# A change to a kernel

A Trainium2 kernel in raw Bass. Each change is traced through the code before it is run; then its result is given, and at the end why.

## The inputs

From the reference program:

~~~python
kernel_name = 'mk_gnn_preln_d4_gnn_r32_72e0b2'
~~~

The reference program's inputs, by name, type and shape:

~~~text
x: float32 [3125, 128]
src: int32 [53125]
dst: int32 [53125]
edge_attr_64: float32 [53125, 64]
edge_type_20: int32 [53125]
edge_weight: float32 [53125]
L0_gnn_W1: float32 [192, 128]
L0_gnn_b1: float32 [128]
L0_gnn_W2: float32 [128, 128]
L0_gnn_b2: float32 [128]
L0_gnn_U1: float32 [256, 128]
L0_gnn_c1: float32 [128]
L0_gnn_U2: float32 [128, 128]
L0_gnn_c2: float32 [128]
L1_gnn_W: float32 [128, 128]
L1_gnn_b: float32 [128]
L1_gnn_bn_gamma: float32 [128]
L1_gnn_bn_beta: float32 [128]
L1_gnn_ln_gamma: float32 [128]
L1_gnn_ln_beta: float32 [128]
L2_gnn_relation_embed: float32 [20, 128]
L3_gnn_qkv_w: float32 [384, 128]
L3_gnn_qkv_b: float32 [384]
L3_gnn_out_w: float32 [128, 128]
L3_gnn_out_b: float32 [128]
~~~

## The kernel

This version passes the check below. Parts that the changes do not touch are left out, as marked.

~~~python
from contextlib import ExitStack, contextmanager
# ... lines 2 to 7 stand in the diff
AX = mybir.AxisListType
P = 128
BIG = 1.0e30
PART = 2
PARTS = 4
PITCH = 136
ROW = 68
def program(nc, x_in, src, dst, attr, etype, eweight, W1, b1, W2, b2, U1, c1, U2, c2, gW, gb, bn_g, bn_b,
            ln_g, ln_b, rel, qkv_w, qkv_b, out_w, out_b, out):
    N, D = x_in.shape
    E, A = attr.shape
    NREL = rel.shape[0]
    WN = 125
    NW = N // WN
    EJ = E // WN
    HEADS = 8
    HD = D // HEADS
    PER_TURN = PART * PARTS
    T = -(-((E + NW * (P - 1)) // P) // PER_TURN) * PER_TURN
    TURNS = T // PER_TURN
    NQ = T // PART
# ... lines 29 to 32 left out
    tables = [nc.dram_tensor(f"table{i}", (N, D), F32, kind="Internal").ap() for i in range(7)]
    tab_p, tab_h, tab_x0, tab_x1, tab_x2, tab_k, tab_v = tables
    by_window = lambda ap: ap.rearrange("(w p) d -> p w d", p=WN)
    by_lane = lambda ap: ap.rearrange("(l t) c -> l t c", l=P)
    outer = ExitStack()
    def keep(name, shape, dt=F32):
        return outer.enter_context(nc.sbuf_tensor(name, shape, dt))
    @contextmanager
    def stage(title):
        snap = nc.snapshot_sems()
        ctx = ExitStack()
        with ctx:
            def sb(name, shape, dt=F32):
                return ctx.enter_context(nc.sbuf_tensor(f"{title}_{name}", shape, dt))
            yield sb, lambda name: nc.alloc_semaphore(f"{title}_{name}")
# ... lines 48 to 65 stand in the diff
        def __call__(self, ins):
            self.n += 1
            ins.then_inc(self.sem, 1)
            self.eng.wait_ge(self.sem, self.n)
    with outer:
        PS = outer.enter_context(nc.psum_tensor("PS", [P, 8 * 512], F32))
        def bank(b, parts, cols, at=0):
# ... lines 73 to 76 left out
        H = keep("H", [WN, NW, D])
        acc = keep("acc", [WN, 2, NW * PITCH])
        accw = [acc[:, k, :].rearrange("p (w c) -> p w c", c=PITCH) for k in range(2)]
# ... lines 80 to 85 stand in the diff
        dmeta = keep("dmeta", [P, T + PER_TURN, 4])
        smeta = keep("smeta", [P, T + PER_TURN, 4])
        tmeta = keep("tmeta", [P, T + PER_TURN, 2])
# ... lines 89 to 94 left out
        W1b = keep("W1b", [A, D])
        W2s = keep("W2s", [D, D])
        U1a = keep("U1a", [D, D])
# ... lines 98 to 104 stand in the diff
        c1col = keep("c1col", [D, 1])
        vecs = keep("vecs", [WN, 6, D])
# ... lines 107 to 112 stand in the diff
            lower = sb("lower", [P, P])
# ... lines 114 to 120 stand in the diff
            ki = sb("ki", [WN, EJ], I32)
            place = sb("place", [WN, 2, EJ], I32)
# ... lines 123 to 127 left out
            meta = sb("meta", [WN, EJ, 8])
# ... lines 129 to 135 left out
            loaded, zero_ready, zeroed = sem("loaded"), sem("zero_ready"), sem("zeroed")
            const_made, consts = sem("const_made"), sem("consts")
            weights_in, turned, turned_out = sem("weights_in"), sem("turned"), sem("turned_out")
# ... lines 139 to 143 left out
            staged, staged_seen = sem("staged"), sem("staged_seen")
            smeta_in = sem("smeta_in")
# ... lines 146 to 151 stand in the diff
                    sp.wait_ge(zero_ready, 1)
                    z = zeros[:, :].unsqueeze(1).broadcast_to([P, TURNS, PER_TURN * ROW])
                    sp.dma_start(dst_rows.rearrange("(l g t) c -> l g (t c)", l=P, t=PER_TURN), z).then_inc(zeroed, 16)
                    z = zeros[:, 0:PER_TURN * 4].unsqueeze(1).broadcast_to([P, TURNS, PER_TURN * 4])
# ... lines 156 to 166 stand in the diff
                    sp.wait_ge(wins, 2)
                    for i in range(2):
                        sp.dma_start(win_tab[i].rearrange("(p q) -> p q", q=4), wvali[:, i, :]).then_inc(wins_out, 16)
                    sp.wait_ge(wins_out, 32)
                    for i, o in enumerate((off_d, off_s)):
                        sp.dma_start(o[:, :], win_tab[i:i + 1, :]).then_inc(wins_in, 16)
                    sp.wait_ge(wins_in, 32)
                    at = attr.rearrange("(p j) a -> p j a", p=WN)
# ... lines 175 to 188 left out
                def _(pool):
# ... lines 190 to 220 left out
                def _(act):
# ... lines 222 to 225 left out
                    def put(c):
                        for h, (lo, n) in enumerate(HALF):
# ... lines 228 to 232 left out
                            act.copy(placebuf[:, :, lo:lo + n], place[:, :, j]).then_inc(staged, 1)
                    put(0)
                    with act.Fori(1, CHUNKS) as c:
                        put(c)
# ... lines 237 to 243 stand in the diff
                    for k in range(2):
                        pe.wait_ge(counted, k + 1)
                        nc.tensor.matmul(bank(2 + k, WN, NW), lower[0:WN, 0:WN], small[:, 1, :], start=True, stop=True)
                        nc.tensor.matmul(bank(4 + k, P, NW), ones[0:WN, :], small[:, 1, :], start=True,
                                         stop=True).then_inc(summed, 1)
                @block.vector
# ... lines 250 to 255 stand in the diff
                        link(v.memset(m[:, T:T + PER_TURN, :], 0.0))
                    dve.wait_ge(const_made, 6)
# ... lines 258 to 260 left out
                    kv, hi, lo, fix, acc_place = (kf[:, i, :] for i in range(5))
                    for k in range(2):
# ... lines 263 to 281 left out
                        total = bank(4 + k, WN, NW)
# ... lines 283 to 300 left out
                        link(v.tensor_tensor(wcmp[:, :, :], tcum[0:TQ, :].unsqueeze(1).broadcast_to([TQ, 4, NW]),
                                             tcol[:, :].unsqueeze(2).broadcast_to([TQ, 4, NW]), ALU.is_le))
                        link(v.tensor_reduce(wval[:, :], wcmp[:, :, :], AX.X, ALU.add))
                        v.tensor_scalar(wvali[:, k, :], wval[:, :], float(NW - 1), float(PITCH), ALU.min,
# ... lines 305 to 312 stand in the diff
        def over_nodes(row):
            return row.unsqueeze(1).broadcast_to([WN, NW, D])
        mean, var, std, rstd = (stat[:, i, :] for i in range(4, 8))
        def normalise(dve, link, squared, rooted, n, src_, eps=1e-5):
# ... lines 317 to 322 left out
            v.tensor_scalar(var, var, 1.0 / D, eps, ALU.mult, ALU.add).then_inc(squared, 1)
# ... lines 324 to 328 left out
        def layernorm_relu(dve, link, squared, rooted, n):
            normalise(dve, link, squared, rooted, n, X[:, :, :])
# ... lines 331 to 337 stand in the diff
                spare = sb("spare", [WN, NW, D]) if width > D else None
                ready, squared, rooted, link_sem = sem("ready"), sem("squared"), sem("rooted"), sem("link")
                picked, turned, turned_out = sem("picked"), sem("turned"), sem("turned_out")
                mixed, finished, stored = sem("mixed"), sem("finished"), sem("stored")
                stride = 256 if width <= 256 else 512
                with nc.Block() as block:
                    @block.vector
                    def _(dve):
                        link = Chain(dve, link_sem)
                        prepare(dve, link, squared, rooted)
                        dve.sem_inc(ready, 1)
                        dve.sem_inc(finished, 1)
# ... lines 350 to 355 stand in the diff
                        act.wait_ge(ready, 1)
                        with act.Fori(0, NW // BATCH) as g:
                            act.wait_ge(turned, g + 1)
                            act.copy(st[:, :, :], source[:, bass.ds(g * BATCH, BATCH), :]).then_inc(picked, 1)
                            act.wait_ge(turned, g + 2)
                            act.wait_ge(mixed, g + 1)
                            act.copy(hT[:, :, :], banks(0, 256, BATCH, D, WN)).then_inc(turned_out, 1)
                    @block.tensor
                    def _(pe):
                        pe.sem_inc(turned, 1)
                        pe.sem_inc(mixed, 1)
                        with pe.Fori(0, NW // BATCH) as g:
                            pe.wait_ge(picked, g + 1)
                            for i in range(BATCH):
                                last = nc.tensor.transpose(bank(0, D, WN, i * 256), st[:, i, :], ident[0:WN, 0:WN])
# ... lines 371 to 373 left out
                            for i in range(BATCH):
                                o = bank(3, WN, width, i * stride)
                                last = nc.tensor.matmul(o, hT[:, i, :], weight, start=True, stop=bias is None)
                                if bias is not None:
                                    last = nc.tensor.matmul(o, ones[0:1, 0:WN], bias, start=False, stop=True)
                            last.then_inc(mixed, 1)
                    @block.sync
                    def _(sp):
                        sp.wait_ge(finished, NW // BATCH + 1)
                        n = 0
                        for o, a in store(spare):
                            sp.dma_start(o, a).then_inc(stored, 16)
                            n += 1
                        if n:
                            sp.wait_ge(stored, 16 * n)
        def edge_pass(kind, table, meta, off, name):
            with stage(name) as (sb, sem):
                MW = 2 if meta is tmeta else 4
                gbuf = sb("gbuf", [P, PARTS, PART, D])
                slot = sb("slot", [P, PARTS, PART], I32)
# ... lines 394 to 406 stand in the diff
                    rows_in = [sem(f"rows_in{p}") for p in range(PARTS)]
                    dl = lambda p: rows[:, p, :, A + 1]
                else:
                    dl = (lambda p: mslot[:, p, :, 2]) if kind == "rel" else (lambda p: mslot[:, p, :, 1])
# ... lines 411 to 423 stand in the diff
                def summed_at(p, cols):
# ... lines 425 to 430 stand in the diff
                    @block.gpsimd
                    def _(pool):
                        def gather(g, p):
                            pool.wait_ge(idx_ready, part(g, p) + 1)
                            pool.sem_inc(idx_seen, 1)
# ... lines 436 to 442 left out
                    def _(sp):
                        if kind == "mlp":
                            def fetch(g, p):
                                sp.wait_ge(released, part(g, p) + 1)
                                sp.dma_start(rows[:, p, :, :], by_src[:, tile(g, p), :]).then_inc(rows_in[p], 16)
                            pipeline(sp, [(0, fetch)])
                    @block.scalar
                    def _(act):
                        if kind != "gcn":
                            act.sem_inc(turned_out, 2)
                        act.sem_inc(made, 2)
# ... lines 454 to 481 stand in the diff
                        def save_sorted(g, p):
# ... lines 483 to 498 stand in the diff
                        if kind != "score":
                            pe.sem_inc(released, 4)
                        if kind == "rel":
                            pe.wait_ge(cleared, 1)
                        def turn(g, p):
                            q = part(g, p)
                            pe.wait_ge(turned_out, q + 1)
                            if kind == "mlp":
                                pe.wait_ge(rows_in[p], g * 16 + 16)
                                pe.sem_inc(pe_seen, 1)
                            else:
                                pe.wait_ge(s_ready, q + 1)
                            for k in range(PART):
# ... lines 512 to 527 stand in the diff
                            q = part(g, p)
                            if kind in ("score", "attend") and p == 0:
# ... lines 530 to 550 stand in the diff
                            pe.wait_ge(s_ready, q + 1)
                            pe.wait_ge(added, q * 2 + 2)
                            if kind == "gcn":
                                pe.wait_ge(landed[p], g * 32 + 32)
# ... lines 555 to 563 stand in the diff
                            last.then_inc(released, 1)
                        pipeline(pe, {"mlp": [(3, turn), (2, mix), (1, total)], "rel": [(3, turn), (2, mix), (1, total)],
                                      "gcn": [(3, spread_keys), (1, mix), (1, total)], "score": [(3, turn), (2, mix)],
                                      "attend": [(3, turn), (2, mix), (1, total)]}[kind])
                    @block.vector
                    def _(dve):
                        v = nc.vector
                        if kind != "mlp":
                            v.tensor_copy(index[:, :], meta[:, :, 0]).then_inc(index_made, 1)
                        v.memset(hm[:, :, :, :], 1.0).then_inc(cleared, 1)
                        v.memset(acc[:, :, :], 0.0).then_inc(cleared, 1)
# ... lines 575 to 585 stand in the diff
                            if kind == "mlp":
# ... lines 587 to 603 stand in the diff
                            dve.wait_ge(turned, q + 1)
                            for k in range(PART):
                                last = v.tensor_scalar(below[:, p, k, :], turned_at(p, P)[:, k, :], mslot[:, p, k, 3:4], 0.0,
                                                       ALU.is_lt, ALU.add, accum_out=rank[:, p % 2, k:k + 1])
                            last.then_inc(rank_written, 1)
                            dve.wait_ge(rank_written, q + 1)
                            dve.wait_ge(mixed, q + 1)
                            v.tensor_tensor(lt[:, p % 2, :, :], iota[:, :].unsqueeze(1).broadcast_to([P, PART, P]),
                                            rank[:, p % 2, :].unsqueeze(2).broadcast_to([P, PART, P]),
                                            ALU.is_equal).then_inc(turned_out, 1)
                        def add_gathered(g, p):
# ... lines 615 to 618 left out
                            v.tensor_tensor(tmp[:, p % 2, :, :], mixed_at(p, P, D), gbuf[:, p, :, :], ALU.add).then_inc(used, 1)
                        def times_relation(g, p):
# ... lines 621 to 623 left out
                            dve.wait_ge(released, q + 3)
                            v.tensor_tensor(hm[:, p % 2, :, 0:D], mixed_at(p, P, D), gbuf[:, p, :, :], ALU.mult).then_inc(used, 1)
                        def score(g, p):
                            q = part(g, p)
# ... lines 628 to 634 stand in the diff
                                            AX.X, ALU.add).then_inc(released, 1)
                        def shift(g, p):
                            q = part(g, p)
                            dve.wait_ge(mixed, q + 3)
                            dve.wait_ge(made, q + 1)
                            v.tensor_tensor(dsc[:, p % 2, :, :], scores[:, tile(g, p), :], mixed_at(p, P, HEADS),
                                            ALU.subtract).then_inc(used, 1)
                        def weigh(g, p):
# ... lines 643 to 645 left out
                            for k in range(PART):
                                last = v.tensor_tensor(
# ... lines 648 to 652 left out
                        at = []
                        def add_up(g, p):
# ... lines 655 to 658 left out
                            dve.wait_ge(released, q + 5)
                            for k in range(PART):
                                dve.wait_ge(added, q * 2 + (k + 3))
                                a = acc[:, k, bass.ds(at[p * PART + k], WIDTH)]
                                v.tensor_tensor(a, summed_at(p, WIDTH)[:, k, :], a, ALU.add).then_inc(added, 1)
                        pipeline(dve, {"mlp": [(3, one_hot), (2, add_gathered), (0, add_up)],
# ... lines 665 to 671 stand in the diff
            G = PER_TURN
            R = G * HEADS
            assert ROUNDS * SLOTS == TURNS
            with stage("max") as (sb, sem):
# ... lines 676 to 683 left out
                cand = sb("cand", [WN, SLOTS, G, HEADS])
                picked, turned, dl_out, scanned, back = (sem("picked"), sem("turned"), sem("dl_out"), sem("scanned"),
                                                         sem("back"))
# ... lines 687 to 692 stand in the diff
                def rounds(eng, steps):
                    for ahead, f in steps:
                        for s in range(ahead):
# ... lines 696 to 704 left out
                with nc.Block() as block:
                    @block.scalar
                    def _(act):
                        def pick(g, p):
# ... lines 709 to 712 left out
                        def lanes(g, p):
# ... lines 714 to 722 left out
                    def _(pe):
                        def turn(g, p):
# ... lines 725 to 747 left out
                    def _(dve):
# ... lines 749 to 766 left out
                        def one_hot(g, p):
# ... lines 768 to 770 left out
                        def keep_best(g, p):
                            t = turn_of(g, p)
                            dve.load(regs, off_d[0:1, bass.ds(t * G, G)])
                            at = [dve.snap(r, min_val=0, max_val=(NW - 1) * PITCH) for r in regs]
# ... lines 775 to 778 left out
                            v.scalar_tensor_tensor(out=cand[:, p, :, :], in0=gap[:, p, :].unsqueeze(2).broadcast_to([WN, G, HEADS]),
                                                   scalar=BIG, in1=m[:, :, 0:HEADS], op0=ALU.mult, op1=ALU.add).then_inc(steps_done, 1)
                            dve.wait_ge(steps_done, t * 2 + 2)
                            for i in range(G):
                                dve.wait_ge(merged, t * G + (i + 1))
                                a = acc[:, i % 2, bass.ds(at[i] + D, HEADS)]
                                last = v.tensor_tensor(a, cand[:, p, i, :], a, ALU.max).then_inc(merged, 1)
                            dve.wait_ge(merged, t * G + (G + 2))
                            dve.sem_inc(kept, 1)
                        dve.sem_inc(merged, 2)
# ... lines 789 to 795 stand in the diff
                lambda g, rows, _: nc.vector.tensor_copy(aux[:, bass.ds(g * BATCH, BATCH), :], rows),
                lambda _: [(by_window(tab_p), aux[:, :, :])])
        edge_pass("mlp", tab_p, None, off_d, "layer0")
        with stage("update0") as (sb, sem):
# ... lines 800 to 808 left out
            with nc.Block() as block:
                @block.vector
                def _(dve):
# ... lines 812 to 825 left out
                def _(act):
# ... lines 827 to 837 left out
                def _(pe):
# ... lines 839 to 876 left out
        with stage("update1") as (sb, sem):
            link_sem, squared, rooted, summed = sem("link"), sem("squared"), sem("rooted"), sem("summed")
            elu_in, elu_out, col_in, stored, done = sem("elu_in"), sem("elu_out"), sem("col_in"), sem("stored"), sem("done")
            brow = sb("brow", [WN, 4, D])
            with nc.Block() as block:
# ... lines 882 to 922 left out
                def _(pe):
                    for k in range(2):
                        pe.wait_ge(col_in, k + 1)
                        for w in range(NW):
                            last = nc.tensor.matmul(bank(k, WN, D), ones[0:WN, 0:WN], H[:, w, :], start=(w == 0), stop=(w == NW - 1))
                        last.then_inc(summed, 1)
                @block.sync
                def _(sp):
# ... lines 931 to 933 left out
        def hop_end(title, last_hop, table_out):
            with stage(title) as (sb, sem):
                link_sem, squared, rooted, stored, done = sem("link"), sem("squared"), sem("rooted"), sem("stored"), sem("done")
                with nc.Block() as block:
                    @block.vector
                    def _(dve):
# ... lines 940 to 956 left out
                    def _(act):
                        root(act, squared, rooted, 1)
                    @block.sync
                    def _(sp):
                        if not last_hop:
                            sp.wait_ge(done, 1)
                            sp.dma_start(by_window(table_out), aux[:, :, :]).then_inc(stored, 16)
                            sp.wait_ge(stored, 16)
# ... lines 965 to 967 left out
        def split_qkv(g, rows, spare):
            w = bass.ds(g * BATCH, BATCH)
# ... lines 970 to 977 stand in the diff
        def last_rows(dve, link, squared, rooted):
            v = nc.vector
            link(v.tensor_tensor(aux[:, :, :], accw[0][:, :, 0:D], accw[1][:, :, 0:D], ALU.add))
# ... lines 981 to 1012 left out
~~~

## The check

Each version is built for the chip and then run in the instruction-level simulator with its race detector on. The run must end, and the outputs must be finite and agree with the reference within bounds. A version can fail by a data race, a semaphore race, a deadlock, NaN or inf, wrong values, a read of memory that it has not written, or a refusal by the build. The simulator fills memory that was never written with NaN and refuses most reads of bytes that still belong to an earlier tile. The race detector takes semaphore waits and drains, with what follows from them, as order. Queue order serves between TensorE's matmuls and transposes, except in the row-tile case below; on another engine it does not order a compute instruction's write after an earlier compute instruction's read, whatever the distance. It also counts as data races, when nothing orders them, two engines on one PSUM bank and 32-partition quadrant, reads included; two matmuls from different row tiles of one tiling mode into one bank and quadrant; and two Pool instructions in which different Q7 cores both read or both write the same 16 partitions, the cores being counted from each operand's start partition. A wait on an engine's compute instruction covers its earlier compute instructions. Most reads of SBUF or PSUM bytes last written under another tensor's name are refused, padding included.

## Change 1, to the kernel above

~~~diff
--- before.py
+++ after.py
@@ -2,6 +2,7 @@
 import concourse.bass as bass
 from concourse import mybir
 F32 = mybir.dt.float32
+BF16 = mybir.dt.bfloat16
 I32 = mybir.dt.int32
 ALU = mybir.AluOpType
 ACT = mybir.ActivationFunctionType
@@ -48,18 +49,30 @@
         nc.clear_and_free_semaphores(nc.allocated_since(snap))
         nc.all_engine_barrier()
     def pipeline(eng, steps):
-        for start in range(-PARTS, 0):
-            for ahead, f in steps:
-                if start + ahead >= 0:
-                    f(0, start + ahead)
-        with eng.Fori(0, TURNS - 1) as g:
+        furthest = max(ahead for ahead, _ in steps)
+        peeled = -(-furthest // PARTS)
+        def straight(parts):
+            for at in parts:
+                for ahead, f in steps:
+                    if 0 <= at + ahead < NQ:
+                        f((at + ahead) // PARTS, (at + ahead) % PARTS)
+        straight(range(-furthest, 0))
+        with eng.Fori(0, TURNS - peeled) as g:
             for p in range(PARTS):
                 for ahead, f in steps:
                     f(g + (p + ahead) // PARTS, (p + ahead) % PARTS)
-        for p in range(PARTS):
-            for ahead, f in steps:
-                if p + ahead < PARTS:
-                    f(TURNS - 1, p + ahead)
+        straight(range((TURNS - peeled) * PARTS, NQ))
+    def split_parts(link, x, out3, part_f, rest):
+        v = nc.vector
+        b = [slice(32 * i, 32 * i + 32) for i in range(3)]
+        link(v.tensor_copy(out3[:, :], x))
+        link(v.tensor_copy(part_f, out3[:, :]))
+        link(v.tensor_tensor(rest, x, part_f, ALU.subtract))
+        for i in (1, 2):
+            link(v.tensor_copy(out3[b[i], :], rest[b[i], :]))
+        link(v.tensor_copy(part_f[b[2], :], out3[b[2], :]))
+        link(v.tensor_tensor(rest[b[2], :], rest[b[2], :], part_f[b[2], :], ALU.subtract))
+        link(v.tensor_copy(out3[b[2], :], rest[b[2], :]))
     class Chain:
         def __init__(self, eng, sem):
             self.eng, self.sem, self.n = eng, sem, 0
@@ -80,6 +93,10 @@
         aux = keep("aux", [WN, NW, D])
         ident = keep("ident", [P, P])
         ones = keep("ones", [P, P])
+        ones_b = keep("ones_b", [P, P], BF16)
+        ident_b = keep("ident_b", [P, P], BF16)
+        ident128 = keep("ident128", [P, P], BF16)
+        lane_diag = keep("lane_diag", [P, P], BF16)
         lane = keep("lane", [P, 1])
         iota = keep("iota", [P, P])
         iota1 = keep("iota1", [P, P])
@@ -98,7 +115,7 @@
         U1b = keep("U1b", [D, D])
         U2s = keep("U2s", [D, D])
         gWs = keep("gWs", [D, D])
-        relS = keep("relS", [NREL, D])
+        relS = keep("relS", [96, D], BF16)
         qkvT = keep("qkvT", [D, 3 * D])
         outT = keep("outT", [D, D])
         rows1 = keep("rows1", [1, 3, D])
@@ -107,6 +124,8 @@
         qkvb = keep("qkvb", [1, 3 * D])
         with stage("places") as (sb, sem):
             raw = sb("raw", [P, 4, D])
+            relraw = sb("relraw", [96, D])
+            relpart = sb("relpart", [96, 2, D])
             keys = sb("keys", [WN, 3, EJ], I32)
             wts = sb("wts", [WN, EJ])
             zeros = sb("zeros", [P, PER_TURN * ROW])
@@ -114,7 +133,7 @@
             wcol = sb("wcol", [WN, NW])
             TQ = T // 4
             tcol = sb("tcol", [TQ, 4])
-            onehot = sb("onehot", [WN, NW, EJ], mybir.dt.bfloat16)
+            onehot = sb("onehot", [WN, NW, EJ], BF16)
             cum = sb("cum", [WN, NW * EJ])
             cumw = cum[:, :].rearrange("p (w j) -> p w j", j=EJ)
             kf = H[:, :, :].rearrange("p w d -> p (w d)")[:, 0:5 * EJ].rearrange("p (i j) -> p i j", i=5)
@@ -146,6 +165,7 @@
             with nc.Block() as block:
                 @block.sync
                 def _(sp):
+                    sp.wait_ge(zero_ready, 1)
                     for i, a in enumerate((dst, src, etype)):
                         sp.dma_start(keys[:, i, :], a.rearrange("(p j) -> p j", p=WN)).then_inc(loaded, 16)
                     sp.dma_start(wts[:, :], eweight.rearrange("(p j) -> p j", p=WN)).then_inc(loaded, 16)
@@ -156,11 +176,12 @@
                     sp.dma_start(src_rows.rearrange("(l g t) c -> l g (t c)", l=P, t=PER_TURN), z).then_inc(zeroed, 16)
                     plain = [(X[:, :, :], by_window(x_in)), (W1a[:, :], W1[0:D, :]), (W1b[:, :], W1[D:D + A, :]),
                              (W2s[:, :], W2), (U1a[:, :], U1[0:D, :]), (U1b[:, :], U1[D:2 * D, :]), (U2s[:, :], U2),
-                             (gWs[:, :], gW), (relS[:, :], rel), (raw[:, 3, :], out_w),
+                             (gWs[:, :], gW), (raw[:, 3, :], out_w),
                              (rows1[:, 0, :], b2.unsqueeze(0)), (rows1[:, 1, :], c2.unsqueeze(0)),
                              (rows1[:, 2, :], b1.unsqueeze(0)), (qkvb[:, :], qkv_b.unsqueeze(0)),
                              (c1col[:, :], c1.unsqueeze(1)),
                              (raw[:, 0:3, :], qkv_w.rearrange("(i p) d -> p i d", p=P))]
+                    plain += [(relraw[32 * i:32 * i + NREL, :], rel) for i in range(3)]
                     plain += [(vecs[:, i, :], a.partition_broadcast(WN)) for i, a in enumerate((gb, bn_g, bn_b, ln_g, ln_b, out_b))]
                     for o, a in plain:
                         sp.dma_start(o, a).then_inc(weights_in, 16)
@@ -237,7 +258,7 @@
                 @block.tensor
                 def _(pe):
                     pe.wait_ge(consts, 2)
-                    pe.wait_ge(weights_in, 16 * 22)
+                    pe.wait_ge(weights_in, 16 * 24)
                     for i in range(3):
                         nc.tensor.transpose(bank(0, P, D, i * D), raw[:, i, :], ident[:, :])
                     nc.tensor.transpose(bank(1, P, D), raw[:, 3, :], ident[:, :]).then_inc(turned, 1)
@@ -250,6 +271,7 @@
                 def _(dve):
                     link = Chain(dve, dve_link)
                     v = nc.vector
+                    v.memset(relraw[:, :], 0.0)
                     v.memset(zeros[:, :], 0.0).then_inc(zero_ready, 1)
                     link(v.memset(meta[:, :, :], 0.0))
                     for m in (dmeta, smeta, tmeta):
@@ -305,8 +327,18 @@
                                         ALU.mult).then_inc(wins, 1)
                     dve.wait_ge(wins, 2)
                     dve.sem_inc(placed, 1)
+                    dve.wait_ge(consts, 2)
+                    v.tensor_copy(ones_b[:, :], ones[:, :])
+                    v.tensor_copy(ident_b[:, :], ident[:, :])
+                    v.tensor_scalar(ident128[:, :], ident[:, :], float(P), None, ALU.mult)
+                    v.tensor_scalar(lane_diag[:, :], ident[:, :], lane[:, 0:1], None, ALU.mult)
+                    dve.wait_ge(weights_in, 16 * 24)
+                    hi_, rest = relpart[:, 0, :], relpart[:, 1, :]
+                    split_parts(link, relraw[:, :], relS, hi_, rest)
         QM = keep("QM", [WN, NW * PITCH])
         qmw = QM[:, :].rearrange("p (w c) -> p w c", c=PITCH)
+        QM3 = keep("QM3", [WN, 3, NW * PITCH], BF16)
+        qm3w = [QM3[:, i, :].rearrange("p (w c) -> p w c", c=PITCH) for i in range(3)]
         scores = keep("scores", [P, T, HEADS])
         def over_windows(col):
             return col.unsqueeze(2).broadcast_to([WN, NW, D])
@@ -331,7 +363,7 @@
             link(nc.vector.scalar_tensor_tensor(out=H[:, :, :], in0=aux[:, :, :], scalar=0.0, in1=over_windows(rstd),
                                                 op0=ALU.max, op1=ALU.mult))
         BATCH = 5
-        def product(title, source, weight, bias, width, prepare, prepare_root, finish, store):
+        def product(title, source, weight, bias, width, prepare, prepare_root, finish, store, at_end=None):
             with stage(title) as (sb, sem):
                 st = sb("st", [WN, BATCH, D])
                 hT = sb("hT", [D, BATCH, WN])
@@ -350,6 +382,9 @@
                         with dve.Fori(0, NW // BATCH) as g:
                             dve.wait_ge(mixed, g + 2)
                             finish(g, banks(3, stride, BATCH, WN, width), spare).then_inc(finished, 1)
+                        if at_end:
+                            dve.wait_ge(finished, NW // BATCH + 1)
+                            at_end(link)
                     @block.scalar
                     def _(act):
                         prepare_root(act, squared, rooted)
@@ -394,13 +429,14 @@
                 mslot = sb("mslot", [P, PARTS, PART, MW])
                 S = sb("S", [P, PARTS, PART, WN])
                 hm = sb("hm", [P, 2, PART, PITCH])
-                lt = sb("lt", [P, 2, PART, P])
+                lt = sb("lt", [P, 2, PART, P], BF16 if kind in ("rel", "score", "attend") else F32)
                 tmp = sb("tmp", [P, 2, PART, D])
                 idx_ready, idx_seen, released = sem("idx_ready"), sem("idx_seen"), sem("released")
                 landed = [sem(f"landed{p}") for p in range(PARTS)]
                 s_ready, turned, turned_out, mixed, used = (sem("s_ready"), sem("turned"), sem("turned_out"),
                                                             sem("mixed"), sem("used"))
                 msg_ready, added, made = sem("msg_ready"), sem("added"), sem("made")
+                meta_ready = sem("meta_ready")
                 index_made, cleared, pe_seen = sem("index_made"), sem("cleared"), sem("pe_seen")
                 if kind == "mlp":
                     rows = sb("rows", [P, PARTS, PART, ROW])
@@ -411,13 +447,16 @@
                 if kind == "gcn":
                     rank = sb("rank", [P, 2, PART])
                     rank_written = sem("rank_written")
+                    lanes = sb("lanes", [P, PARTS, PART], BF16)
                     below = sb("below", [P, PARTS, PART, P])
                 if kind == "rel":
-                    toh = sb("toh", [P, PARTS, PART, NREL])
+                    toh = sb("toh", [P, PARTS, PART, 3 * 32], BF16)
                 if kind in ("score", "attend"):
+                    Sb = sb("Sb", [P, PARTS, PART, WN], BF16)
                     product_done = sem("product_done")
                     dsc = sb("dsc", [P, 2, PART, HEADS])
                 WIDTH = {"mlp": D + 2, "gcn": D, "rel": D + 1, "attend": D + HEADS}.get(kind)
+                rows_free = {"gcn": released, "score": used, "mlp": used, "rel": used, "attend": msg_ready}[kind]
                 part = lambda g, p: g * PARTS + p
                 tile = lambda g, p: bass.ds(g * PER_TURN + p * PART, PART)
                 by_src = by_lane(dst_rows)
@@ -425,6 +464,8 @@
                     return PS[0:WN, (p % 2) * 512:(p % 2) * 512 + PART * 256].rearrange("n (k c) -> n k c", k=PART)[:, :, 0:cols]
                 def turned_at(p, parts, cols=P):
                     return PS[0:parts, (2 + p % 2) * 512:(2 + p % 2) * 512 + PART * 256].rearrange("n (k c) -> n k c", k=PART)[:, :, 0:cols]
+                def turned_b(p, parts, cols=P):
+                    return PS[0:parts, (2 + p % 2) * 512:(2 + p % 2) * 512 + P].bitcast(BF16).rearrange("n (k c) -> n k c", k=PART)[:, :, 0:cols]
                 def mixed_at(p, parts, cols):
                     return PS[0:parts, (4 + p % 2) * 512:(4 + p % 2) * 512 + PART * 256].rearrange("n (k c) -> n k c", k=PART)[:, :, 0:cols]
                 with nc.Block() as block:
@@ -454,28 +495,32 @@
                         if kind != "mlp":
                             act.wait_ge(index_made, 1)
                         def pick(g, p):
-                            act.wait_ge(released, part(g, p) + 1)
+                            act.wait_ge(rows_free, part(g, p) + 1)
                             if kind == "mlp":
                                 act.wait_ge(rows_in[p], g * 16 + 16)
                                 act.copy(slot[:, p, :], rows[:, p, :, A]).then_inc(idx_ready, 1)
                             else:
-                                act.copy(mslot[:, p, :, :], meta[:, tile(g, p), :])
                                 act.copy(slot[:, p, :], index[:, tile(g, p)]).then_inc(idx_ready, 1)
+                        def pick_meta(g, p):
+                            act.wait_ge(released, part(g, p) + 1)
+                            if kind == "gcn":
+                                act.copy(lanes[:, p, :], meta[:, tile(g, p), 1])
+                            act.copy(mslot[:, p, :, :], meta[:, tile(g, p), :]).then_inc(meta_ready, 1)
                         def evacuate(g, p):
                             q = part(g, p)
-                            parts, cols = {"mlp": (A, P), "rel": (NREL, P)}.get(kind, (WN, P))
+                            parts = {"mlp": A, "rel": 96}.get(kind, WN)
                             act.wait_ge(turned, q + 1)
                             act.wait_ge(mixed, q + 1)
-                            act.copy(lt[0:parts, p % 2, :, 0:cols], turned_at(p, parts, cols)).then_inc(turned_out, 1)
+                            act.copy(lt[0:parts, p % 2, :, :], turned_at(p, parts) if kind == "mlp" else turned_b(p, parts)).then_inc(turned_out, 1)
                         def relu(g, p):
                             q = part(g, p)
-                            act.wait_ge(used, q + 3)
+                            act.wait_ge(used, q + 5)
                             act.wait_ge(released, q + 3)
                             nc.scalar.activation(hm[:, p % 2, :, 0:D], tmp[:, p % 2, :, :], ACT.Relu)
                             act.copy(hm[:, p % 2, :, D], rows[:, p, :, A + 2]).then_inc(made, 1)
                         def exponent(g, p):
                             q = part(g, p)
-                            act.wait_ge(used, q + 3)
+                            act.wait_ge(used, q + 5)
                             act.wait_ge(released, q + 3)
                             nc.scalar.activation(hm[:, p % 2, :, D:D + HEADS], dsc[:, p % 2, :, :], ACT.Exp,
                                                  scale=float(HD) ** -0.5).then_inc(made, 1)
@@ -483,16 +528,14 @@
                             act.wait_ge(mixed, part(g, p) + 3)
                             act.copy(tmeta[:, tile(g, p), :], mixed_at(p, P, 2)).then_inc(used, 1)
                         if kind == "mlp":
-                            pipeline(act, [(4, pick), (3, evacuate), (2, relu)])
+                            pipeline(act, [(5, pick), (3, evacuate), (2, relu)])
                         elif kind == "gcn":
-                            act.sem_inc(used, 2)
-                            pipeline(act, [(4, pick), (1, save_sorted)])
-                        elif kind == "rel":
-                            pipeline(act, [(4, pick), (3, evacuate)])
-                        elif kind == "score":
-                            pipeline(act, [(4, pick), (3, evacuate)])
+                            act.sem_inc(used, 4)
+                            pipeline(act, [(4, pick), (4, pick_meta), (1, save_sorted)])
+                        elif kind in ("rel", "score"):
+                            pipeline(act, [(5, pick), (4, pick_meta), (3, evacuate)])
                         else:
-                            pipeline(act, [(4, pick), (3, evacuate), (2, exponent)])
+                            pipeline(act, [(5, pick), (4, pick_meta), (3, evacuate), (2, exponent)])
                     @block.tensor
                     def _(pe):
                         pe.sem_inc(mixed, 2)
@@ -512,16 +555,17 @@
                                 if kind == "mlp":
                                     last = nc.tensor.transpose(turned_at(p, A)[:, k, :], rows[:, p, k, 0:A], ident[:, :])
                                 elif kind == "rel":
-                                    last = nc.tensor.transpose(turned_at(p, NREL)[:, k, :], toh[:, p, k, :], ident[:, :])
+                                    last = nc.tensor.transpose(turned_b(p, 96)[:, k, :], toh[:, p, k, :], ident_b[:, :])
                                 else:
-                                    last = nc.tensor.transpose(turned_at(p, WN)[:, k, :], S[:, p, k, :], ident[:, :])
+                                    last = nc.tensor.transpose(turned_b(p, WN)[:, k, :], Sb[:, p, k, :], ident_b[:, :])
                             last.then_inc(turned, 1)
                         def spread_keys(g, p):
                             pe.wait_ge(turned_out, part(g, p) + 1)
-                            pe.wait_ge(idx_ready, part(g, p) + 1)
+                            pe.wait_ge(meta_ready, part(g, p) + 1)
                             for k in range(PART):
-                                last = nc.tensor.matmul(turned_at(p, P)[:, k, :], mslot[:, p, k, 3:4].broadcast_to([P, P]),
-                                                        ident[:, :], start=True, stop=True)
+                                o = turned_at(p, P)[:, k, :]
+                                nc.tensor.matmul(o, lanes[:, p, k:k + 1].broadcast_to([P, P]), ident128[:, :], start=True, stop=False)
+                                last = nc.tensor.matmul(o, ones_b[:, :], lane_diag[:, :], start=False, stop=True)
                             last.then_inc(turned, 1)
                         regs = [pe.alloc_register(f"{name}_pe_window{i}") for i in range(PER_TURN)]
                         def mix(g, p):
@@ -530,21 +574,20 @@
                                 pe.load(regs, off[0:1, bass.ds(g * PER_TURN, PER_TURN)])
                             at = [pe.snap(regs[p * PART + k], min_val=0, max_val=(NW - 1) * PITCH) for k in range(PART)] if kind in ("score", "attend") else None
                             pe.wait_ge(turned_out, q + 3)
-                            pe.wait_ge(used, q + 1)
+                            pe.wait_ge(used, q + 3)
                             for k in range(PART):
                                 lhs = lt[:, p % 2, k, :]
                                 if kind == "mlp":
                                     last = nc.tensor.matmul(mixed_at(p, P, D)[:, k, :], lhs[0:A, :], W1b[:, :], start=True, stop=True)
                                 elif kind == "rel":
-                                    last = nc.tensor.matmul(mixed_at(p, P, D)[:, k, :], lhs[0:NREL, :], relS[:, :], start=True, stop=True)
+                                    last = nc.tensor.matmul(mixed_at(p, P, D)[:, k, :], lhs[0:96, :], relS[:, :], start=True, stop=True)
                                 elif kind == "gcn":
                                     last = nc.tensor.matmul(mixed_at(p, P, 2)[:, k, :], lhs, mslot[:, p, k, 0:2], start=True, stop=True)
-                                elif kind == "score":
-                                    last = nc.tensor.matmul(mixed_at(p, P, D)[:, k, :], lhs[0:WN, :],
-                                                            QM[:, bass.ds(at[k], D)], start=True, stop=True)
                                 else:
-                                    last = nc.tensor.matmul(mixed_at(p, P, HEADS)[:, k, :], lhs[0:WN, :],
-                                                            QM[:, bass.ds(at[k] + D, HEADS)], start=True, stop=True)
+                                    cols, skip = (D, 0) if kind == "score" else (HEADS, D)
+                                    for i in range(3):
+                                        last = nc.tensor.matmul(mixed_at(p, P, cols)[:, k, :], lhs[0:WN, :],
+                                                                QM3[:, i, bass.ds(at[k] + skip, cols)], start=(i == 0), stop=(i == 2))
                             last.then_inc(mixed, 1)
                         def total(g, p):
                             q = part(g, p)
@@ -555,9 +598,9 @@
                             elif kind == "mlp":
                                 pe.wait_ge(made, q + 3)
                             elif kind == "rel":
-                                pe.wait_ge(used, q + 3)
+                                pe.wait_ge(used, q + 5)
                             else:
-                                pe.wait_ge(msg_ready, q + 1)
+                                pe.wait_ge(msg_ready, q + 5)
                             for k in range(PART):
                                 rhs = gbuf[:, p, k, :] if kind == "gcn" else hm[:, p % 2, k, 0:WIDTH]
                                 last = nc.tensor.matmul(summed_at(p, WIDTH)[:, k, :], S[:, p, k, :], rhs, start=True, stop=True)
@@ -575,11 +618,13 @@
                         dve.wait_ge(cleared, 2)
                         dve.sem_inc(added, 4)
                         if kind != "gcn":
-                            dve.sem_inc(used, 2)
+                            dve.sem_inc(used, 4)
                         if kind == "gcn":
                             dve.sem_inc(turned_out, 2)
                         if kind == "score":
                             dve.sem_inc(released, 4)
+                        if kind == "attend":
+                            dve.sem_inc(msg_ready, 4)
                         def one_hot(g, p):
                             q = part(g, p)
                             dve.wait_ge(released, q + 1)
@@ -587,17 +632,21 @@
                                 dve.wait_ge(rows_in[p], g * 16 + 16)
                                 v.tensor_copy(dmeta[:, tile(g, p), :], rows[:, p, :, A:ROW])
                             else:
-                                dve.wait_ge(idx_ready, q + 1)
+                                dve.wait_ge(meta_ready, q + 1)
                             if kind == "gcn":
                                 for k in range(PART):
                                     last = v.tensor_scalar(S[:, p, k, :], iota1[:, 0:WN], mslot[:, p, k, 1:2],
                                                            mslot[:, p, k, 2:3], ALU.is_equal, ALU.mult)
                             else:
-                                last = v.tensor_tensor(S[:, p, :, :], iota1[:, 0:WN].unsqueeze(1).broadcast_to([P, PART, WN]),
+                                last = v.tensor_tensor((Sb if kind == "score" else S)[:, p, :, :], iota1[:, 0:WN].unsqueeze(1).broadcast_to([P, PART, WN]),
+                                                       dl(p).unsqueeze(2).broadcast_to([P, PART, WN]), ALU.is_equal)
+                            if kind == "attend":
+                                last = v.tensor_tensor(Sb[:, p, :, :], iota1[:, 0:WN].unsqueeze(1).broadcast_to([P, PART, WN]),
                                                        dl(p).unsqueeze(2).broadcast_to([P, PART, WN]), ALU.is_equal)
                             if kind == "rel":
-                                last = v.tensor_tensor(toh[:, p, :, :], iota[:, 0:NREL].unsqueeze(1).broadcast_to([P, PART, NREL]),
-                                                       mslot[:, p, :, 1].unsqueeze(2).broadcast_to([P, PART, NREL]), ALU.is_equal)
+                                last = v.tensor_tensor(toh[:, p, :, :].rearrange("e k (c r) -> e k c r", c=3),
+                                                       iota[:, 0:32].unsqueeze(1).unsqueeze(1).broadcast_to([P, PART, 3, 32]),
+                                                       mslot[:, p, :, 1:2].unsqueeze(2).broadcast_to([P, PART, 3, 32]), ALU.is_equal)
                             last.then_inc(s_ready, 1)
                         def sort_tile(g, p):
                             q = part(g, p)
@@ -628,7 +677,7 @@
                             dve.wait_ge(mixed, q + 3)
                             dve.wait_ge(landed[p], g * 32 + 32)
                             v.tensor_tensor(tmp[:, p % 2, :, :], mixed_at(p, P, D), gbuf[:, p, :, :], ALU.mult).then_inc(used, 1)
-                            dve.wait_ge(used, q + 3)
+                            dve.wait_ge(used, q + 5)
                             dve.sem_inc(product_done, 1)
                             v.tensor_reduce(scores[:, tile(g, p), :],
                                             tmp[:, p % 2, :, :].rearrange("e k (h d) -> e k h d", h=HEADS),
@@ -665,7 +714,7 @@
                                        "gcn": [(3, one_hot), (2, sort_tile), (0, add_up)],
                                        "rel": [(3, one_hot), (2, times_relation), (0, add_up)],
                                        "score": [(3, one_hot), (1, score)],
-                                       "attend": [(3, one_hot), (2, shift), (2, weigh), (0, add_up)]}[kind])
+                                       "attend": [(3, one_hot), (1, weigh), (2, shift), (0, add_up)]}[kind])
         def greatest_scores():
             SLOTS = 5
             ROUNDS = TURNS // SLOTS
@@ -687,6 +736,7 @@
                 back_out, s_ready, spread, kept, link_sem = (sem("back_out"), sem("s_ready"), sem("spread"), sem("kept"),
                                                              sem("link"))
                 steps_done, cleared, merged, pe_seen = sem("steps_done"), sem("cleared"), sem("merged"), sem("pe_seen")
+                link2 = sem("link2")
                 turn_of = lambda g, p: g * SLOTS + p
                 turned_at = lambda p, at: bank(p % 3, R, P, at)
                 spread_at = lambda p: bank(4 + p % 3, WN, G * (HEADS + 1))
@@ -789,7 +839,9 @@
                         dve.sem_inc(scanned, 2)
                         rounds(dve, [(2, scan), (2, one_hot), (0, keep_best)])
                         dve.wait_ge(merged, T + 2)
-                        v.tensor_tensor(qmw[:, :, D:D + HEADS], accw[0][:, :, D:D + HEADS], accw[1][:, :, D:D + HEADS], ALU.max)
+                        link = Chain(dve, link2)
+                        link(v.tensor_tensor(qmw[:, :, D:D + HEADS], accw[0][:, :, D:D + HEADS], accw[1][:, :, D:D + HEADS], ALU.max))
+                        split_columns(link, D, D + HEADS, aux[:, :, 0:HEADS])
         def first_norm(dve, link, squared, rooted):
             layernorm_relu(dve, link, squared, rooted, 1)
         product("rows0", H, W1a[:, :], rows1[:, 2, :], D, first_norm, lambda act, s, r: root(act, s, r, 1),
@@ -970,8 +1022,18 @@
             nc.vector.tensor_copy(qmw[:, w, 0:D], rows[:, :, 0:D])
             nc.vector.tensor_copy(aux[:, w, :], rows[:, :, D:2 * D])
             return nc.vector.tensor_copy(spare[:, w, :], rows[:, :, 2 * D:3 * D])
+        def split_columns(link, lo, hi, rest):
+            v = nc.vector
+            q = qmw[:, :, lo:hi]
+            link(v.tensor_copy(qm3w[0][:, :, lo:hi], q))
+            link(v.tensor_tensor(rest, q, qm3w[0][:, :, lo:hi], ALU.subtract))
+            link(v.tensor_copy(qm3w[1][:, :, lo:hi], rest))
+            link(v.tensor_tensor(rest, rest, qm3w[1][:, :, lo:hi], ALU.subtract))
+            v.tensor_copy(qm3w[2][:, :, lo:hi], rest)
+        X3 = H[:, :, :]
         product("qkv", H, qkvT[:, :], qkvb[:, :], 3 * D, first_norm, lambda act, s, r: root(act, s, r, 1), split_qkv,
-                lambda spare: [(by_window(tab_k), aux[:, :, :]), (by_window(tab_v), spare[:, :, :])])
+                lambda spare: [(by_window(tab_k), aux[:, :, :]), (by_window(tab_v), spare[:, :, :])],
+                lambda link: split_columns(link, 0, D, X3))
         edge_pass("score", tab_k, tmeta, off_d, "scores")
         greatest_scores()
         edge_pass("attend", tab_v, tmeta, off_d, "attend")
~~~

### Trace

1. The hunks, in order.
 - `BF16` alias.
 - `pipeline` is rewritten with `furthest`, `peeled` and `straight`. `split_parts` is new.
 - New bf16 constants `ones_b`, `ident_b`, `ident128`, `lane_diag`.
 - `relS` becomes bf16 [96, D], fed from the new `relraw` and `relpart`.
 - Sync waits `zero_ready` first. `weights_in` goes from 22 to 24 DMAs. DVE gains a tail in "places".
 - `QM3` is new, [WN, 3, NW*PITCH] bf16.
 - `product` gains `at_end`.
 - `edge_pass`: `lt` bf16 in three kinds, `meta_ready`, `lanes`, a 96-wide `toh`, `Sb`, `rows_free`, `turned_b`. `pick` is split into `pick` and `pick_meta`, `used` now starts at 4, and `msg_ready` starts at 4 in attend.
 - `greatest_scores` and the qkv product call `split_columns`.

2. `pipeline` trips. With furthest 5, peeled = 2. `straight(range(-5, 0))` runs `pick` for parts 0..4. The loop runs g = 0..TURNS-3; its largest target is p + ahead = 8, that is turn g+2 = TURNS-1, part 0. The tail covers the last 8 values of `at` under `< NQ`, and NQ = TURNS*4. Each step runs exactly once per part. With furthest 0 (`fetch`), peeled = 0, the loop covers all TURNS and both straight runs are empty. With 3 or 4, peeled = 1. The tail starts at p = 0, and `mix` snaps its registers on each call, so parts 2 and 3 use the load from the previous turn's part 0.

3. "places". Could the DMAs into `relraw` race its memset? The memset precedes `v.memset(zeros...).then_inc(zero_ready, 1)` on DVE, and sync waits for it at its first line. A wait on a compute instruction covers the earlier compute instructions on its engine. DVE waits for nothing before that, so sync is not stuck. Count of `plain`: 15 + 3 + 6 = 24, and PE and DVE both wait 16*24. Rows NREL..31 of each block stay zero.

4. `split_parts`: block 0 holds bf16(x), block 1 bf16 of the rest, block 2 bf16 of the second rest; every step goes through `link`. Two-input operations start in the same quadrant (0 or 64). The constants read `ident` and `ones` after `consts` reaches 2, as PE does, and `lane` after `const_made`. Their readers come after the stage's `all_engine_barrier`.

5. `used` arithmetic. The initial value rises from 2 to 4, and the visible waits move by 2: `mix` q+1 to q+3, `relu` and `exponent` q+3 to q+5, rel's `total` q+5, `score` q+5. `mix(q)` needs 4+(q-1), so consumer q-2 is done and bank 4+p%2 is free. gcn increments 4 on act. `msg_ready`: initial 4, `total` waits q+5, so `weigh(q)` is done.

6. `pick` now waits `rows_free >= q+1`. With initial 4 that means the consumer of q-4 has finished reading `gbuf[:, p]`. Does that also cover `slot`? That consumer waited `landed[p]` at its count of 32 per turn, so the gather reading `slot` was over. The visible `score` waits landed; gcn waits it on PE before `released`. The waits in `add_gathered`, `times_relation` and `weigh` are partly left out. `mslot` and `lanes` are written by `pick_meta` after `released >= q+1`, that is after `total(q-4)` or, in score, after the reduce of q-4. Readers wait `meta_ready`, whose increment follows the `lanes` copy.

7. Deadlock by running trips. Attend, trip i: act's `pick(i+5)` needs `weigh(i+1)`, DVE trip i. Before it stands `one_hot(i+3)`, needing `pick_meta(i+3)` (act trip i-1) and `total(i-1)` (PE trip i-2). `weigh(i+1)` needs `exponent(i+1)`, act trip i-1, which needs `shift(i+1)`, DVE trip i-1. No cycle. `shift(i+2)` follows and needs `mix(i+2)`, which needs `evacuate(i+2)`, act trip i-1.
 Score: `pick(i+5)` needs `score(i+1)`, DVE trip i, which needs `mix(i+1)`, PE trip i-1. Closed.
 Mlp: `pick(i+5)` needs rows fetched after `total(i+1)`, PE trip i; this needs `relu(i+1)`, act trip i-1, `evacuate(i+2)`, act trip i-1, and `add_up(i-1)`, DVE trip i-1. First case i = -1: `pick(4)` needs `total(0)`, needing `relu(0)` at trip -2. It runs.
 Rel: `times_relation(i+1)` lies in DVE trip i-1. Fine.

8. Score's `tmp[:, p%2]`: is the write of q ordered after the reduce of q-2 on DVE at the tail, where no `one_hot` waits? `score(q-1)` waits `used >= q+4`, its own product, which comes after the reduce of q-2 in the queue; that wait covers it.

9. PSUM forms. `turned_b` takes 128 fp32 words as 256 bf16, two runs of 128, within bank 2+p%2. The Trainium skill (PSUM page) says a transpose of 2-byte elements writes aligned pairs; unit step and even runs place each element correctly. ScalarE may read bf16 there. `turned_out >= q+1` means `evacuate(q-2)` is over before the bank is rewritten.
 `mix` in score: three matmuls, start only at i = 0, the groups of k = 0 and k = 1 in succession; likewise the pair in `spread_keys`. The PSUM page states that a later `first_mm` clears bits, not data, so a finished k = 0 group survives.

10. Operands. All matmul pairs agree: bf16 `lt` with `relS` or `QM3`, bf16 `lanes` with `ident128`, fp32 elsewhere. `toh` compares [P, PART, 3, 32], three free dimensions. rel's `lhs[0:96]` is written by `evacuate` with parts = 96.

11. gcn keys: `spread_keys` now gives 128*column 1 + lane[n] in place of column 3. Products reach 125*128 = 16000, exact in fp32, and every factor is an integer below 256 or 128 itself, exact in bf16. Padding gives a key below 128, under every real one since column 1 is compared with `iota1`, so pads stay below real edges. Whether column 3 was built as 128*column 1 + lane stands in lines left out; nothing printed contradicts it.

12. `split_columns`. In qkv it writes `H` as scratch after `finished` reaches NW/BATCH+1; that follows the last `mixed`, hence `picked`, hence act's last read of `H`. The stored tensors are `aux` and `spare`, not touched. In `greatest_scores` the scratch is `aux`, whose DMA to `tab_k` ended behind `stored`. Columns 0:D are filled before score reads them, D:D+8 before attend does. Any later use of `H` stands in omitted lines. Three bf16 parts carry about 24 bits, so accuracy holds.

13. Space: `QM3` alone adds about 20 KiB per partition and the total cannot be formed.

14. Forecast: no fault is met. The riskiest new access is the gather into `gbuf` and `slot` running one part further ahead under `rows_free`; `act.wait_ge(rows_free, part(g, p) + 1)` with the initial 4 closes it. The key's definition and the total space remain unseen.

Verdict before the run: it passes the check (chance of passing: 82 in 100).

### Result

The version passed the check.

## Why change 1 passed

A near version failed with a data race:

~~~text
RaceCondition: Single-core race (core 0)
READ(attend_S) without proper synchronization with prior op WRITE(attend_S) which is DVE instruction #7697, but this READ is only synchronized with DVE instructions through #7696.
Prior Instruction I-8518 : DVE TensorTensor wait:S[attend_meta_ready]>=1 out=[dt.float32@attend_S_set:[[1000, 128], [1, 250]]] in=[dt.float32@iota1_set:[[128, 128], [0, 2], [1, 125]], dt.float32@attend_mslot_set+1:[[16, 128], [2, 2], [0, 125]]] op=AluOpType.is_equal 
Current Instruction I-8519 : DVE TensorCopy out=[dt.bfloat16@attend_Sb_set:[[1000, 128], [1, 250]]] in=[dt.float32@attend_S_set:[[1000, 128], [1, 250]]]  update:S[attend_s_ready]++1
~~~

From that version to this one:

~~~diff
--- before.py
+++ after.py
@@ -608,5 +608,5 @@
                         pipeline(pe, {"mlp": [(3, turn), (2, mix), (1, total)], "rel": [(3, turn), (2, mix), (1, total)],
                                       "gcn": [(3, spread_keys), (1, mix), (1, total)], "score": [(3, turn), (2, mix)],
-                                      "attend": [(3, turn), (2, mix), (0, total)]}[kind])
+                                      "attend": [(3, turn), (2, mix), (1, total)]}[kind])
                     @block.vector
                     def _(dve):
@@ -642,5 +642,6 @@
                                                        dl(p).unsqueeze(2).broadcast_to([P, PART, WN]), ALU.is_equal)
                             if kind == "attend":
-                                last = v.tensor_copy(Sb[:, p, :, :], S[:, p, :, :])
+                                last = v.tensor_tensor(Sb[:, p, :, :], iota1[:, 0:WN].unsqueeze(1).broadcast_to([P, PART, WN]),
+                                                       dl(p).unsqueeze(2).broadcast_to([P, PART, WN]), ALU.is_equal)
                             if kind == "rel":
                                 last = v.tensor_tensor(toh[:, p, :, :].rearrange("e k (c r) -> e k c r", c=3),
@@ -714,5 +715,5 @@
                                        "rel": [(3, one_hot), (2, times_relation), (0, add_up)],
                                        "score": [(3, one_hot), (1, score)],
-                                       "attend": [(3, one_hot), (2, shift), (0, add_up), (1, weigh)]}[kind])
+                                       "attend": [(3, one_hot), (1, weigh), (2, shift), (0, add_up)]}[kind])
         def greatest_scores():
             SLOTS = 5
~~~

The riskiest place is the attend branch of `one_hot`, where two one-hot copies are needed: fp32 `S` for `total` and bf16 `Sb` for `turn`. The new code fills `Sb` by a second `v.tensor_tensor(Sb[:, p, :, :], iota1...` with `dl(p)`, so neither DVE instruction reads the other's output. `dve.wait_ge(meta_ready, q + 1)` covers the shared `mslot` input, and `last.then_inc(s_ready, 1)` on the second instruction lets PE's `pe.wait_ge(s_ready, q + 1)` cover both writes, since a wait on an engine's compute instruction covers its earlier compute instructions.

The near version had `v.tensor_copy(Sb[:, p, :, :], S[:, p, :, :])` directly behind the write of `S`, with no wait. The message names that pair: I-8518 writes `attend_S`, I-8519 reads it, synchronized only through #7696 while the write is #7697. The VectorE page of the Trainium skill gives the rule: the pipeline drain does not make a same-engine read after write safe.

The two versions also differ in attend's step orders: `total` moved from 0 to 1 ahead on PE, and `weigh` moved in front of `shift` and `add_up` on DVE. The message says nothing of these. By the code, `pick` now waits on `msg_ready`, which `weigh` feeds, but nothing shown says that the near version's order would have stopped.

On a chip. No chip run of this version is shown, and a pass in the simulator leaves that open.

The trace in hindsight. The forecast was right, but no step examined the place where the near version failed: the two adjacent DVE writes of `S` and `Sb` in attend got no line of their own. Steps 5 to 8 carry the pass, with the recounted semaphore values and the attend order.

Step 10 is false in "fp32 elsewhere": the second matmul of `spread_keys` pairs `ones_b` with `lane_diag`, both bf16, so that pair agrees too. Step 2 is wrong in "the previous turn's part 0": parts 2 and 3 use the load made at part 0 of their own turn, one trip earlier. Step 11 bounds the products only; the sum with the lane reaches at most 16000 + 127 = 16127, still exact.

Steps 6, 11, 12 and 13 rested partly on left-out lines: the `landed` waits, the build of column 3, later uses of `H`, and the space total. The pass settles these for the check.

To carry over. When a change adds a second copy of a tile on VectorE, check whether the copy reads the first tile with no wait between them or recomputes it from inputs that a wait already covers.
